# Two-layer adjacency attention on graph pairs with split half-precision products

A Trainium2 kernel in raw Bass, and a series of changes to it. Each change is traced through the code, then its result is given.

The kernel works on pairs of graphs, 512 tokens each, in a software pipeline: turn `s` projects pair `s`, runs the first layer's masked attention for pair `s - 1`, and runs the second layer's normalised relation product for pair `s - 2`. Every engine block walks the same list `PLAN`. Turns 0 and 1 and the last four are unrolled, and a `Fori` loop runs two turns per trip in between. The tensor engine multiplies fp16 high and low halves and transposes fp32 tiles into eight PSUM banks, the scalar engine makes the high halves, exponentials and squares, the vector engine makes the low halves except those of `v`, masks, scales and layer-norm statistics, and gpsimd does powers, residual adds and the low halves of `v`. Order between the engines comes from counting semaphores, and inside the turns nearly all awaited values are computed from `s` and the step index.

## The inputs

The reference program's inputs, by name, type and shape:

~~~text
x: float32 [64, 256, 512]
adj: float32 [256, 256]
L0_gnn_Wq: float32 [512, 512]
L0_gnn_bq: float32 [512]
L0_gnn_Wk: float32 [512, 512]
L0_gnn_bk: float32 [512]
L0_gnn_Wv: float32 [512, 512]
L0_gnn_bv: float32 [512]
L1_gnn_Wq: float32 [512, 512]
L1_gnn_Wk: float32 [512, 512]
L1_gnn_Wv: float32 [512, 512]
~~~

## The kernel

This version passes the check below.

~~~python
import concourse.bass as bass
from concourse import mybir
from contextlib import ExitStack
def adjacency_attention_two_layers(
    nc: bass.Bass,
    x: bass.AP,
    adj: bass.AP,
    wq0: bass.AP,
    bq0: bass.AP,
    wk0: bass.AP,
    bk0: bass.AP,
    wv0: bass.AP,
    bv0: bass.AP,
    wq1: bass.AP,
    wk1: bass.AP,
    wv1: bass.AP,
    out: bass.AP,
):
    fp32 = mybir.dt.float32
    fp16 = mybir.dt.float16
    ALU = mybir.AluOpType
    ACT = mybir.ActivationFunctionType
    GRAPHS, N, D = x.shape
    HEADS, HD = 8, 64
    P = 128
    PAIRS = GRAPHS // 2
    TOK = 2 * N
    TILES = TOK // P
    NT = N // P
    KT = D // P
    UNITS = 2 * HEADS
    EPS = 1e-5
    WS = 32.0
    QS = -WS * HD ** -0.5
    SCORE = -1.0 / (QS * WS * HD ** 0.5)
    MASK = 1.0e9 / SCORE
    SPLIT = ((0, 0), (0, 1), (1, 0))
    BIG = 3.0e38
    SLOTS = [("v", 0), ("v", 1), ("v", 2), ("v", 3), ("rq", 0), ("q", 0), ("rq", 1), ("k", 0),
             ("rq", 2), ("q", 1), ("rq", 3), ("k", 1), ("rv", 0), ("rel", 0), ("q", 2), ("rel", 1),
             ("k", 2), ("rv", 1), ("rv", 2), ("q", 3), ("rv", 3), ("k", 3),
             ("out", 0), ("out", 1), ("out", 2), ("out", 3)]
    SCORES_AT = [0, 1, 2, 3, 5, 6, 7, 8, 10, 11, 12, 13, 15, 16, 17, 18]
    EXTRA = {0: [("ht", c) for c in range(KT)], 4: [("rht", c) for c in range(KT)],
             14: [("rel_scale", 0)], 16: [("rel_scale", 1)],
             18: [("relt", 0)], 20: [("relt", 1)],
             9: [("ln0_stats", 0)], 11: [("ln0_scale", 0)], 12: [("ln0_apply", 0)],
             23: [("ln1_stats", 0)], 24: [("ln1_scale", 0)], 25: [("ln1_apply", 0)]}
    PLAN = [("turn", 0)]
    for at, big in enumerate(SLOTS):
        PLAN += EXTRA.get(at, [])
        if at in SCORES_AT:
            PLAN.append(("scores", SCORES_AT.index(at)))
        if at - 2 in SCORES_AT:
            PLAN.append(("probs_t", SCORES_AT.index(at - 2)))
        if at in SCORES_AT:
            PLAN.append(("exp", SCORES_AT.index(at)))
        PLAN.append(big)
        if at - 3 in SCORES_AT:
            u = SCORES_AT.index(at - 3)
            PLAN.append(("pv", u))
            if u % 4 == 3:
                PLAN.append(("norm", u // 4))
    PROJECT = [st for st in PLAN if st[0] in ("ht", "q", "k", "v")]
    RELATE = [st for st in PLAN if st[0] in ("rht", "rq", "rv", "rel", "relt", "out")]
    HALVED = [st for st in RELATE if st[0] in ("rht", "rq", "rv", "relt")]
    NPC, NRC, NRH = len(PROJECT), len(RELATE), len(HALVED)
    def unit(u):
        return u // 4, (u % 4) // 2, u % 2
    xv = x.rearrange("(n g) (t p) d -> n p (g t) d", g=2, p=P)
    ov = out.rearrange("(n g) (t p) d -> n p (g t) d", g=2, p=P)
    ctx = ExitStack()
    with ctx:
        def sb(name, shape, dt=fp32):
            return ctx.enter_context(nc.sbuf_tensor(name, shape, dt))
        def bank(name, shape):
            return ctx.enter_context(nc.psum_tensor(name, shape, fp32))
        def sem(name):
            return ctx.enter_context(nc.semaphore(name))
        wq = sb("wq", [P, 2, KT, D], fp16)
        wk = sb("wk", [P, 2, KT, D], fp16)
        wv = sb("wv", [P, 2, KT, D], fp16)
        wm = sb("wm", [P, 2, KT, D], fp16)
        wvt = sb("wvt", [P, 2, KT, D], fp16)
        bq = sb("bq", [P, KT])
        bk = sb("bk", [P, KT])
        bv = sb("bv", [P, D])
        ident = sb("ident", [P, P])
        adj_in = sb("adj_in", [P, NT, N])
        mask = sb("mask", [P, NT, N])
        adj_t = sb("adj_t", [P, NT, N])
        half = sb("half", [P, TILES])
        x_in = sb("x_in", [P, TILES, D])
        h0 = sb("h0", [P, TILES, D])
        h0t = sb("h0t", [P, 2, KT, TOK], fp16)
        q_st = sb("q_st", [P, KT, 2, TOK], fp16)
        k_st = sb("k_st", [P, KT, 2, 2, TOK], fp16)
        v_sum = sb("v_sum", [P, 2, D])
        v = sb("v", [P, 2, 2, TILES, D], fp16)
        x_res = sb("x_res", [P, 2, TILES, D])
        masked = sb("masked", [P, 2, NT, N])
        neg_max = sb("neg_max", [P, 2, NT])
        probs = sb("probs", [P, 2, NT, N])
        row_sum = sb("row_sum", [P, 2, TILES, 2])
        row_inv = sb("row_inv", [P, 2, TILES, 2])
        probs_t = sb("probs_t", [P, 2, 2, NT, N], fp16)
        attn = sb("attn", [P, 2, TILES * 2, HD])
        h1 = sb("h1", [P, TILES, D])
        h1t = sb("h1t", [P, 2, KT, TOK], fp16)
        rq = sb("rq", [P, 2, KT, TOK], fp16)
        rv = sb("rv", [P, 2, TILES, D], fp16)
        rel = sb("rel", [P, 2, NT, N])
        rel_n = sb("rel_n", [P, 2, NT, N])
        rel_t = sb("rel_t", [P, 2, 2, NT, N], fp16)
        squares = sb("squares", [P, 2, NT, N])
        sq_sum = sb("sq_sum", [P, 2, NT])
        sq_pow = sb("sq_pow", [P, 2, NT])
        sq_work = sb("sq_work", [P, NT])
        rel_inv = sb("rel_inv", [P, 2, NT])
        result = sb("result", [P, 2, D])
        stats = sb("stats", [P, 2, TILES, 6])
        moments = sb("moments", [P, 2, TILES, 2])
        var = sb("var", [P, 2, TILES])
        guess = sb("guess", [P, 2, TILES])
        ln_work = sb("ln_work", [P, 2, TILES])
        rstd = sb("rstd", [P, 2, TILES])
        shift = sb("shift", [P, 2, TILES])
        S = [bank(f"S{i}", [P, NT, N]) for i in range(2)]
        PT = bank("PT", [P, NT, N])
        O = bank("O", [P, TILES * 2, HD])
        PB = [bank(f"PB{i}", [P, TOK]) for i in range(2)]
        RB = [bank(f"RB{i}", [P, TOK]) for i in range(2)]
        x_loaded = sem("x_loaded")
        res_loaded = [sem(f"res_loaded{i}") for i in range(2)]
        w_loaded = [sem(f"w_loaded{i}") for i in range(6)]
        small_loaded = sem("small_loaded")
        adj_loaded = sem("adj_loaded")
        k_doubled = [sem(f"k_doubled{m}") for m in range(KT)]
        stored = [sem(f"stored{i}") for i in range(2)]
        consts_ready = sem("consts_ready")
        ident_zero = sem("ident_zero")
        w_high = sem("w_high")
        w_low = sem("w_low")
        scaled = sem("scaled")
        setup_product = sem("setup_product")
        setup_high = sem("setup_high")
        setup_done = sem("setup_done")
        p_product = sem("p_product")
        p_high = sem("p_high")
        p_done = sem("p_done")
        v_low = sem("v_low")
        scored = sem("scored")
        maxed = sem("maxed")
        exped = sem("exped")
        transposed = sem("transposed")
        pt_high = sem("pt_high")
        pt_low = sem("pt_low")
        summed = sem("summed")
        inverted = sem("inverted")
        normed = sem("normed")
        residual = sem("residual")
        settled = sem("settled")
        r_product = sem("r_product")
        r_high = sem("r_high")
        r_done = sem("r_done")
        squared = sem("squared")
        rel_guess = sem("rel_guess")
        rel_steps = sem("rel_steps")
        rel_scale = sem("rel_scale")
        rel_normed = sem("rel_normed")
        ln_steps = [sem(f"ln_steps{i}") for i in range(2)]
        ln_var = [sem(f"ln_var{i}") for i in range(2)]
        ln_guess = [sem(f"ln_guess{i}") for i in range(2)]
        ln_scale = [sem(f"ln_scale{i}") for i in range(2)]
        ln_done = [sem(f"ln_done{i}") for i in range(2)]
        block = ctx.enter_context(nc.Block())
        def need(eng, semaphore, value):
            if not (isinstance(value, int) and value <= 0):
                eng.wait_ge(semaphore, value)
        def stages(s, last):
            if not isinstance(s, int):
                return True, True, True, True, True
            return s < last, 1 <= s <= last, s >= 2, s + 1 < last, s + 2 < last
        def turns(eng, turn, between):
            turn(0, 0)
            between()
            turn(1, 1)
            with eng.Fori(0, (PAIRS - 4) // 2) as i:
                for odd in range(2):
                    turn(2 * i + 2 + odd, odd)
            for s in range(PAIRS - 2, PAIRS + 2):
                turn(s, s % 2)
        @block.sync
        def _(sp):
            sp.dma_start(x_in[:, :, :], xv[0]).then_inc(x_loaded, 16)
            stage = [x_res[:, 0, :, :], x_res[:, 1, :, :], h1[:, :, :]]
            for n, w in enumerate((wq0, wk0, wv0)):
                sp.dma_start(stage[n], w.rearrange("(t p) n -> p t n", p=P)).then_inc(w_loaded[n], 16)
            sp.dma_start(adj_in[:, :, :], adj.rearrange("(t p) n -> p t n", p=P)).then_inc(adj_loaded, 16)
            for n, w in enumerate((wq1, wk1, wv1)):
                sp.wait_ge(w_low, n + 1)
                sp.dma_start(stage[n], w.rearrange("(t p) n -> p t n", p=P)).then_inc(w_loaded[3 + n], 16)
            sp.wait_ge(ln_done[0], 1)
            sp.dma_start(x_in[:, :, :], xv[1]).then_inc(x_loaded, 16)
            def between():
                sp.wait_ge(setup_done, 2 * KT + 1)
            def turn(s, odd):
                project, attend, relate, ln0, load = stages(s, PAIRS)
                a, l = s - 1, s - 2
                par = 1 - odd
                for kind, n in PLAN:
                    if kind == "turn" and attend:
                        if relate:
                            need(sp, r_done, NRC * l)
                        sp.dma_start(x_res[:, par, :, :], xv[a]).then_inc(res_loaded[par], 16)
                    elif kind == "k" and project:
                        sp.wait_ge(p_done, NPC * s + PROJECT.index(("k", n)) + 1)
                        for e in range(2):
                            own, other = slice(e * HD, (e + 1) * HD), slice((1 - e) * HD, (2 - e) * HD)
                            sp.dma_start(k_st[other, n, e, :, :], k_st[own, n, e, :, :]).then_inc(k_doubled[n], 16)
                    elif kind == "ln0_apply" and load:
                        sp.wait_ge(ln_done[0], s + 2)
                        sp.dma_start(x_in[:, :, :], xv[s + 2]).then_inc(x_loaded, 16)
                    elif kind == "out" and relate:
                        sp.wait_ge(r_done, NRC * l + RELATE.index(("out", n)) + 1)
                        sp.dma_start(ov[l][:, n, :], result[:, n % 2, :]).then_inc(stored[n % 2], 16)
            turns(sp, turn, between)
            for i in range(2):
                sp.wait_ge(stored[i], 16 * PAIRS * TILES // 2)
        @block.gpsimd
        def _(pool):
            nc.gpsimd.memset(ident[:, :], 0.0).then_inc(ident_zero, 1)
            nc.gpsimd.memset(half[:, :], -0.5).then_inc(consts_ready, 1)
            pool.wait_ge(ident_zero, 1)
            nc.gpsimd.affine_select(out=ident[:, :], in_=ident[:, :], compare_op=ALU.not_equal, fill=1.0,
                                    base=0, pattern=[[-1, P]], channel_multiplier=1).then_inc(consts_ready, 1)
            pool.wait_ge(consts_ready, 2)
            def ln_power(layer, count):
                pool.wait_ge(ln_var[layer], count)
                nc.gpsimd.tensor_tensor(guess[:, layer, :], var[:, layer, :], half[:, :],
                                        ALU.pow).then_inc(ln_guess[layer], 1)
            ln_power(0, 1)
            def turn(s, odd):
                project, attend, relate, ln0, _ = stages(s, PAIRS)
                a, l = s - 1, s - 2
                par = 1 - odd
                for kind, n in PLAN:
                    if kind == "v" and project:
                        pool.wait_ge(p_high, NPC * s + PROJECT.index(("v", n)) + 1)
                        nc.gpsimd.tensor_tensor(v[:, odd, 1, n, :], v_sum[:, n % 2, :], v[:, odd, 0, n, :],
                                                ALU.subtract).then_inc(v_low, 1)
                    elif kind == "ln0_scale" and ln0:
                        ln_power(0, s + 2)
                    elif kind == "ln1_scale" and attend:
                        ln_power(1, a + 1)
                    elif kind == "norm" and attend:
                        if n == 0:
                            pool.wait_ge(res_loaded[par], 8 * (a - par) + 16)
                        pool.wait_ge(normed, KT * a + n + 1)
                        cols = x_res[:, par, :, n * P:(n + 1) * P]
                        nc.gpsimd.tensor_tensor(cols, cols,
                                                attn[:, n % 2, :, :].rearrange("p (t e) d -> p t (e d)", e=2),
                                                ALU.add).then_inc(residual, 1)
                    elif kind == "rel" and relate:
                        pool.wait_ge(squared, 2 * l + n + 1)
                        nc.gpsimd.tensor_tensor(sq_pow[:, n, :], sq_sum[:, n, :], half[:, 0:NT],
                                                ALU.pow).then_inc(rel_guess, 1)
                        pool.wait_ge(rel_scale, 2 * l + n + 1)
                        need(pool, r_product, NRC * l)
                        nc.gpsimd.tensor_tensor(rel_n[:, n, :, :], rel[:, n, :, :],
                                                rel_inv[:, n, :].unsqueeze(2).broadcast_to([P, NT, N]),
                                                ALU.mult).then_inc(rel_normed, 1)
            turns(pool, turn, lambda: None)
        @block.scalar
        def _(act):
            act.dma_start(bq[:, :], bq0.rearrange("(m p) -> p m", p=P),
                          allow_slow_non_contiguous=True).then_inc(small_loaded, 16)
            act.dma_start(bk[:, :], bk0.rearrange("(m p) -> p m", p=P),
                          allow_slow_non_contiguous=True).then_inc(small_loaded, 16)
            act.dma_start(bv[:, :], bv0.partition_broadcast(P)).then_inc(small_loaded, 16)
            stage = [x_res[:, 0, :, :], x_res[:, 1, :, :], h1[:, :, :]]
            for n, (w, scale) in enumerate(((wq, QS), (wk, WS), (wv, WS))):
                act.wait_ge(w_loaded[n], 16)
                nc.scalar.activation(w[:, 0, :, :], stage[n], ACT.Copy, scale=scale).then_inc(w_high, 1)
            def ln_apply(layer, src, dst, count):
                act.wait_ge(ln_scale[layer], count)
                for t in range(TILES):
                    ins = nc.scalar.activation(dst[:, t, :], src[:, t, :], ACT.Identity,
                                               scale=rstd[:, layer, t:t + 1], bias=shift[:, layer, t:t + 1])
                ins.then_inc(ln_done[layer], 1)
            ln_apply(0, x_in[:, :, :], h0, 1)
            act.wait_ge(scaled, 1)
            def between():
                for n in range(2 * KT):
                    act.wait_ge(setup_product, n + 1)
                    dst = (wm if n < KT else wvt)[:, 0, n % KT, :]
                    nc.scalar.activation(dst, S[n % 2][:, :, :], ACT.Copy, scale=WS).then_inc(setup_high, 1)
            def turn(s, odd):
                project, attend, relate, ln0, _ = stages(s, PAIRS)
                a, l = s - 1, s - 2
                par = 1 - odd
                for kind, n in PLAN:
                    if kind in ("ht", "q", "k") and project:
                        c = PROJECT.index((kind, n))
                        act.wait_ge(p_product, NPC * s + c + 1)
                        src = PB[c % 2]
                        if kind == "ht":
                            nc.scalar.activation(h0t[:, 0, n, :], src[:, :], ACT.Relu).then_inc(p_high, 1)
                            continue
                        if attend:
                            act.wait_ge(scored, UNITS * a + 4 * n + 4)
                        for e in range(2):
                            own = slice(e * HD, (e + 1) * HD)
                            dst = q_st[own, n, e, :] if kind == "q" else k_st[own, n, e, 0, :]
                            bias = (bq if kind == "q" else bk)[own, n:n + 1]
                            ins = nc.scalar.activation(dst, src[own, :], ACT.Identity, bias=bias)
                        ins.then_inc(p_high, 1)
                    elif kind == "v" and project:
                        if attend:
                            need(act, summed, UNITS * a)
                        act.wait_ge(p_done, NPC * s + PROJECT.index(("v", n)) + 1)
                        nc.scalar.activation(v[:, odd, 0, n, :], v_sum[:, n % 2, :], ACT.Copy).then_inc(p_high, 1)
                    elif kind == "exp" and attend:
                        m, g, e = unit(n)
                        act.wait_ge(maxed, UNITS * a + n + 1)
                        need(act, transposed, UNITS * a + n - 1 if n else UNITS * a)
                        if n % 4 == 0:
                            need(act, normed, KT * a + m - 1 if m else KT * a)
                        for i in range(NT):
                            ins = nc.scalar.activation(probs[:, n % 2, i, :], masked[:, n % 2, i, :], ACT.Exp,
                                                       bias=neg_max[:, n % 2, i:i + 1], scale=-1.0,
                                                       accum_out=row_sum[:, m % 2, g * NT + i, e:e + 1])
                        ins.then_inc(exped, 1)
                    elif kind == "probs_t" and attend:
                        act.wait_ge(transposed, UNITS * a + n + 1)
                        need(act, summed, UNITS * a + n - 1 if n else UNITS * a)
                        nc.scalar.activation(probs_t[:, n % 2, 0, :, :], PT[:, :, :], ACT.Copy).then_inc(pt_high, 1)
                    elif kind in ("rht", "rq", "rv", "relt") and relate:
                        c = RELATE.index((kind, n))
                        act.wait_ge(r_product, NRC * l + c + 1)
                        dst = {"rht": h1t[:, 0, n % KT, :], "rq": rq[:, 0, n % KT, :], "rv": rv[:, 0, n % TILES, :],
                               "relt": rel_t[:, n % 2, 0, :, :].rearrange("p t n -> p (t n)")}[kind]
                        nc.scalar.activation(dst, RB[c % 2][:, :],
                                             ACT.Relu if kind == "rht" else ACT.Copy).then_inc(r_high, 1)
                    elif kind == "rel" and relate:
                        act.wait_ge(r_done, NRC * l + RELATE.index(("rel", n)) + 1)
                        for i in range(NT):
                            ins = nc.scalar.activation(squares[:, n, i, :], rel[:, n, i, :], ACT.Square,
                                                       accum_out=sq_sum[:, n, i:i + 1])
                        ins.then_inc(squared, 1)
                    elif kind == "ln0_apply" and ln0:
                        act.wait_ge(p_product, NPC * s + KT)
                        ln_apply(0, x_in[:, :, :], h0, s + 2)
                    elif kind == "ln1_apply" and attend:
                        if relate:
                            act.wait_ge(r_product, NRC * l + KT)
                        ln_apply(1, x_res[:, par, :, :], h1, a + 1)
            turns(act, turn, between)
        @block.vector
        def _(dve):
            def settle():
                dve.sem_inc(settled, 1)
            def refine(value, y, work, result_, done, steps, base):
                nc.vector.tensor_tensor(work, y, value, ALU.mult).then_inc(steps, 1)
                dve.wait_ge(steps, base + 1)
                nc.vector.tensor_tensor(work, work, y, ALU.mult).then_inc(steps, 1)
                dve.wait_ge(steps, base + 2)
                nc.vector.tensor_scalar(work, work, -0.5, 1.5, ALU.mult, ALU.add).then_inc(steps, 1)
                dve.wait_ge(steps, base + 3)
                nc.vector.tensor_tensor(result_, y, work, ALU.mult).then_inc(done, 1)
            LN_STEPS = 6
            def ln_stats(layer, src, count):
                base = LN_STEPS * (count - 1)
                for t in range(TILES):
                    ins = nc.vector.bn_stats(stats[:, layer, t, :], src[:, t, :])
                ins.then_inc(ln_steps[layer], 1)
                dve.wait_ge(ln_steps[layer], base + 1)
                settle()
                for t in range(TILES):
                    ins = nc.vector.bn_aggr(moments[:, layer, t, :], stats[:, layer, t, :])
                ins.then_inc(ln_steps[layer], 1)
                dve.wait_ge(ln_steps[layer], base + 2)
                nc.vector.tensor_scalar(var[:, layer, :], moments[:, layer, :, 1], EPS, None,
                                        ALU.add).then_inc(ln_var[layer], 1)
            def ln_scales(layer, count):
                base = LN_STEPS * (count - 1)
                dve.wait_ge(ln_guess[layer], count)
                refine(var[:, layer, :], guess[:, layer, :], ln_work[:, layer, :], rstd[:, layer, :],
                       ln_steps[layer], ln_steps[layer], base + 2)
                dve.wait_ge(ln_steps[layer], base + LN_STEPS)
                nc.vector.scalar_tensor_tensor(shift[:, layer, :], moments[:, layer, :, 0], -1.0,
                                               rstd[:, layer, :], ALU.mult, ALU.mult).then_inc(ln_scale[layer], 1)
            dve.wait_ge(x_loaded, 16)
            ln_stats(0, x_in[:, :, :], 1)
            stage = [x_res[:, 0, :, :], x_res[:, 1, :, :], h1[:, :, :]]
            for n, (w, scale) in enumerate(((wq, QS), (wk, WS), (wv, WS))):
                dve.wait_ge(w_high, n + 1)
                nc.vector.scalar_tensor_tensor(w[:, 1, :, :].rearrange("p t n -> p (t n)"),
                                               stage[n].rearrange("p t n -> p (t n)"), scale,
                                               w[:, 0, :, :].rearrange("p t n -> p (t n)"),
                                               ALU.mult, ALU.subtract).then_inc(w_low, 1)
                if n == 0:
                    ln_scales(0, 1)
            dve.wait_ge(small_loaded, 48)
            for b, scale in ((bq, QS), (bk, WS), (bv, WS)):
                ins = nc.vector.tensor_scalar(b[:, :], b[:, :], scale, None, ALU.mult)
            dve.wait_ge(adj_loaded, 16)
            nc.vector.tensor_scalar(mask[:, :, :], adj_in[:, :, :], 0.0, MASK,
                                    ALU.is_equal, ALU.mult).then_inc(scaled, 1)
            dve.wait_ge(scaled, 1)
            def between():
                for n in range(2 * KT):
                    dve.wait_ge(setup_high, n + 1)
                    w = (wm if n < KT else wvt)
                    nc.vector.scalar_tensor_tensor(w[:, 1, n % KT, :], S[n % 2][:, :, :].rearrange("p t n -> p (t n)"),
                                                   WS, w[:, 0, n % KT, :], ALU.mult, ALU.subtract).then_inc(setup_done, 1)
                dve.wait_ge(setup_product, 2 * KT + 1)
                nc.vector.tensor_copy(adj_t[:, :, :], S[0][:, :, :]).then_inc(setup_done, 1)
            def turn(s, odd):
                project, attend, relate, ln0, _ = stages(s, PAIRS)
                a, l = s - 1, s - 2
                par = 1 - odd
                for kind, n in PLAN:
                    if kind == "ht" and project:
                        c = PROJECT.index((kind, n))
                        dve.wait_ge(p_high, NPC * s + c + 1)
                        nc.vector.scalar_tensor_tensor(h0t[:, 1, n, :], PB[c % 2][:, :], 0.0, h0t[:, 0, n, :],
                                                       ALU.max, ALU.subtract).then_inc(p_done, 1)
                    elif kind in ("q", "k") and project:
                        c = PROJECT.index((kind, n))
                        dve.wait_ge(p_high, NPC * s + c + 1)
                        for e in range(2):
                            own, other = slice(e * HD, (e + 1) * HD), slice((1 - e) * HD, (2 - e) * HD)
                            if kind == "q":
                                hi, lo, b = q_st[own, n, e, :], q_st[other, n, e, :], bq
                            else:
                                hi, lo, b = k_st[own, n, e, 0, :], k_st[own, n, e, 1, :], bk
                            ins = nc.vector.scalar_tensor_tensor(lo, PB[c % 2][own, :], b[own, n:n + 1], hi,
                                                                 ALU.add, ALU.subtract)
                        ins.then_inc(p_done, 1)
                    elif kind == "v" and project:
                        c = PROJECT.index((kind, n))
                        dve.wait_ge(p_product, NPC * s + c + 1)
                        need(dve, v_low, TILES * s + n - 1 if n else TILES * s)
                        nc.vector.tensor_tensor(v_sum[:, n % 2, :], PB[c % 2][:, :], bv[:, :],
                                                ALU.add).then_inc(p_done, 1)
                    elif kind == "scores" and attend:
                        dve.wait_ge(scored, UNITS * a + n + 1)
                        need(dve, exped, UNITS * a + n - 1 if n else UNITS * a)
                        settle()
                        for i in range(NT):
                            ins = nc.vector.tensor_tensor_reduce(
                                out=masked[:, n % 2, i, :], in0=S[n % 2][:, i, :], in1=mask[:, i, :],
                                scale=SCORE, scalar=BIG, op0=ALU.add, op1=ALU.min,
                                accum_out=neg_max[:, n % 2, i:i + 1])
                        ins.then_inc(maxed, 1)
                    elif kind == "probs_t" and attend:
                        dve.wait_ge(pt_high, UNITS * a + n + 1)
                        nc.vector.tensor_tensor(probs_t[:, n % 2, 1, :, :], PT[:, :, :], probs_t[:, n % 2, 0, :, :],
                                                ALU.subtract).then_inc(pt_low, 1)
                    elif kind == "norm" and attend:
                        dve.wait_ge(summed, UNITS * a + 4 * n + 4)
                        nc.vector.reciprocal(row_inv[:, n % 2, :, :], row_sum[:, n % 2, :, :]).then_inc(inverted, 1)
                        dve.wait_ge(inverted, KT * a + n + 1)
                        need(dve, residual, KT * a + n - 1 if n else KT * a)
                        inv = row_inv[:, n % 2, :, :].rearrange("p t e -> p (t e)")
                        nc.vector.scalar_tensor_tensor(attn[:, n % 2, :, :], O[:, :, :], 1.0 / WS,
                                                       inv.unsqueeze(2).broadcast_to([P, TILES * 2, HD]),
                                                       ALU.mult, ALU.mult).then_inc(normed, 1)
                    elif kind in ("rht", "rq", "rv", "relt") and relate:
                        c = RELATE.index((kind, n))
                        dve.wait_ge(r_high, NRH * l + HALVED.index((kind, n)) + 1)
                        hi, lo = {"rht": (h1t[:, 0, n % KT, :], h1t[:, 1, n % KT, :]),
                                  "rq": (rq[:, 0, n % KT, :], rq[:, 1, n % KT, :]),
                                  "rv": (rv[:, 0, n % TILES, :], rv[:, 1, n % TILES, :]),
                                  "relt": (rel_t[:, n % 2, 0, :, :].rearrange("p t n -> p (t n)"),
                                           rel_t[:, n % 2, 1, :, :].rearrange("p t n -> p (t n)"))}[kind]
                        if kind == "rht":
                            nc.vector.scalar_tensor_tensor(lo, RB[c % 2][:, :], 0.0, hi,
                                                           ALU.max, ALU.subtract).then_inc(r_done, 1)
                        else:
                            nc.vector.tensor_tensor(lo, RB[c % 2][:, :], hi, ALU.subtract).then_inc(r_done, 1)
                    elif kind == "rel" and relate:
                        c = RELATE.index((kind, n))
                        dve.wait_ge(r_product, NRC * l + c + 1)
                        need(dve, rel_normed, 2 * l)
                        nc.vector.tensor_tensor(rel[:, n, :, :], RB[c % 2][:, :].rearrange("p (t n) -> p t n", t=NT),
                                                adj_t[:, :, :], ALU.mult).then_inc(r_done, 1)
                    elif kind == "out" and relate:
                        c = RELATE.index((kind, n))
                        dve.wait_ge(r_product, NRC * l + c + 1)
                        need(dve, stored[n % 2], 16 * (2 * l + n // 2))
                        nc.vector.scalar_tensor_tensor(result[:, n % 2, :], RB[c % 2][:, :], 1.0 / WS,
                                                       x_res[:, odd, n, :], ALU.mult, ALU.add).then_inc(r_done, 1)
                    elif kind == "rel_scale" and relate:
                        dve.wait_ge(rel_guess, 2 * l + n + 1)
                        refine(sq_sum[:, n, :], sq_pow[:, n, :], sq_work[:, :], rel_inv[:, n, :], rel_scale,
                               rel_steps, 6 * l + 3 * n)
                    elif kind == "ln0_stats" and ln0:
                        dve.wait_ge(x_loaded, 16 * (s + 2))
                        ln_stats(0, x_in[:, :, :], s + 2)
                    elif kind == "ln0_scale" and ln0:
                        ln_scales(0, s + 2)
                    elif kind == "ln1_stats" and attend:
                        dve.wait_ge(residual, KT * (a + 1))
                        ln_stats(1, x_res[:, par, :, :], a + 1)
                    elif kind == "ln1_scale" and attend:
                        ln_scales(1, a + 1)
            turns(dve, turn, between)
        @block.tensor
        def _(pe):
            def product(dst, left, right, pairs):
                for n, (i, j) in enumerate(pairs):
                    ins = nc.tensor.matmul(dst, left(i), right(j), start=(n == 0), stop=(n == len(pairs) - 1))
                return ins
            over_features = [((h1_, k), (h2_, k)) for k in range(KT) for h1_, h2_ in SPLIT]
            def col(n, size=P):
                return slice(n * size, (n + 1) * size)
            pe.wait_ge(consts_ready, 2)
            def between():
                for n in range(2 * KT + 1):
                    need(pe, setup_done, n - 1)
                    if n < KT:
                        if n == 0:
                            pe.wait_ge(w_loaded[3], 16)
                            pe.wait_ge(w_loaded[4], 16)
                        for k in range(KT):
                            ins = nc.tensor.matmul(S[n % 2][:, :, :].rearrange("p t n -> p (t n)"),
                                                   x_res[:, 0, k, col(n)], x_res[:, 1, k, :],
                                                   start=(k == 0), stop=(k == KT - 1))
                    elif n < 2 * KT:
                        if n == KT:
                            pe.wait_ge(w_loaded[5], 16)
                        flat = S[n % 2][:, :, :].rearrange("p t n -> p (t n)")
                        for k in range(KT):
                            ins = nc.tensor.transpose(flat[:, col(k)], h1[:, k, col(n - KT)], ident[:, :])
                    else:
                        pe.wait_ge(adj_loaded, 16)
                        for i in range(NT):
                            for j in range(NT):
                                ins = nc.tensor.transpose(S[0][:, i, col(j)], adj_in[:, j, col(i)], ident[:, :])
                    ins.then_inc(setup_product, 1)
                pe.wait_ge(setup_done, 2 * KT + 1)
            def turn(s, odd):
                project, attend, relate, _, _ = stages(s, PAIRS)
                a, l = s - 1, s - 2
                par = 1 - odd
                for kind, n in PLAN:
                    if kind in ("ht", "q", "k", "v") and project:
                        c = PROJECT.index((kind, n))
                        dst = PB[c % 2]
                        need(pe, p_done, NPC * s + c - 1)
                        if kind == "ht":
                            if n == 0:
                                pe.wait_ge(ln_done[0], s + 1)
                            for t in range(TILES):
                                ins = nc.tensor.transpose(dst[:, col(t)], h0[:, t, col(n)], ident[:, :])
                        elif kind == "v":
                            if n == 0:
                                if isinstance(s, int) and s == 0:
                                    pe.wait_ge(w_low, 3)
                                pe.wait_ge(p_done, NPC * s + KT)
                            ins = product(dst[:, :], lambda i: h0t[:, i[0], i[1], col(n)],
                                          lambda j: wv[:, j[0], j[1], :], over_features)
                        else:
                            w = wq if kind == "q" else wk
                            ins = product(dst[:, :], lambda i: w[:, i[0], i[1], col(n)],
                                          lambda j: h0t[:, j[0], j[1], :], over_features)
                        ins.then_inc(p_product, 1)
                    elif kind == "scores" and attend:
                        m, g, e = unit(n)
                        if n % 4 == 0:
                            pe.wait_ge(k_doubled[m], 32 * (a + 1))
                        need(pe, maxed, UNITS * a + n - 1 if n else UNITS * a)
                        for i in range(NT):
                            ins = product(S[n % 2][:, i, :], lambda _: q_st[:, m, e, col(g * NT + i)],
                                          lambda h: k_st[:, m, e, h, col(g, N)], [(0, 0), (0, 1)])
                        ins.then_inc(scored, 1)
                    elif kind == "probs_t" and attend:
                        pe.wait_ge(exped, UNITS * a + n + 1)
                        need(pe, pt_low, UNITS * a + n)
                        for i in range(NT):
                            for j in range(NT):
                                ins = nc.tensor.transpose(PT[:, j, col(i)], probs[:, n % 2, i, col(j)], ident[:, :])
                        ins.then_inc(transposed, 1)
                    elif kind == "pv" and attend:
                        m, g, e = unit(n)
                        if n == 0:
                            pe.wait_ge(v_low, TILES * (a + 1))
                        if n % 4 == 0:
                            need(pe, normed, KT * a + m)
                        pe.wait_ge(pt_low, UNITS * a + n + 1)
                        for i in range(NT):
                            ins = product(O[:, (g * NT + i) * 2 + e, :],
                                          lambda k: probs_t[:, n % 2, k[0], k[1], col(i)],
                                          lambda k: v[:, par, k[0], g * NT + k[1], col(2 * m + e, HD)],
                                          [((h1_, j), (h2_, j)) for j in range(NT) for h1_, h2_ in SPLIT])
                        ins.then_inc(summed, 1)
                    elif kind in ("rht", "rq", "rv", "rel", "relt", "out") and relate:
                        c = RELATE.index((kind, n))
                        dst = RB[c % 2]
                        need(pe, r_done, NRC * l + c - 1 if c else NRC * l)
                        if kind == "rht":
                            if n == 0:
                                pe.wait_ge(ln_done[1], l + 1)
                            for t in range(TILES):
                                ins = nc.tensor.transpose(dst[:, col(t)], h1[:, t, col(n)], ident[:, :])
                        elif kind == "rq":
                            if n == 0:
                                pe.wait_ge(r_done, NRC * l + KT)
                            ins = product(dst[:, :], lambda i: wm[:, i[0], i[1], col(n)],
                                          lambda j: h1t[:, j[0], j[1], :], over_features)
                        elif kind == "rv":
                            ins = product(dst[:, :], lambda i: h1t[:, i[0], i[1], col(n)],
                                          lambda j: wvt[:, j[0], j[1], :], over_features)
                        elif kind == "rel":
                            if n == 0:
                                pe.wait_ge(r_done, NRC * l + RELATE.index(("rq", KT - 1)) + 1)
                            for i in range(NT):
                                ins = product(dst[:, col(i, N)], lambda k: rq[:, k[0], k[1], col(n * NT + i)],
                                              lambda k: h1t[:, k[0], k[1], col(n, N)], over_features)
                        elif kind == "relt":
                            pe.wait_ge(rel_normed, 2 * l + n + 1)
                            for j in range(NT):
                                for i in range(NT):
                                    ins = nc.tensor.transpose(dst[:, j * N + i * P:j * N + (i + 1) * P],
                                                              rel_n[:, n, i, col(j)], ident[:, :])
                        else:
                            if n == 0:
                                pe.wait_ge(r_done, NRC * l + c)
                            g, i = n // NT, n % NT
                            ins = product(dst[:, :], lambda k: rel_t[:, g, k[0], k[1], col(i)],
                                          lambda k: rv[:, k[0], g * NT + k[1], :],
                                          [((h1_, j), (h2_, j)) for j in range(NT) for h1_, h2_ in SPLIT])
                        ins.then_inc(r_product, 1)
            turns(pe, turn, between)
_INS = ['x', 'adj', 'L0_gnn_Wq', 'L0_gnn_bq', 'L0_gnn_Wk', 'L0_gnn_bk', 'L0_gnn_Wv', 'L0_gnn_bv',
        'L1_gnn_Wq', 'L1_gnn_Wk', 'L1_gnn_Wv']
def kernel(**inputs):
    import numpy as _np
    import concourse.bacc as _bacc
    from concourse import mybir as _mybir
    from concourse.bass_utils import run_bass_kernel_spmd as _run
    nc = _bacc.Bacc("TRN2", target_bir_lowering=False, num_devices=1)
    arrays, args = {}, []
    for name in _INS:
        a = _np.ascontiguousarray(inputs[name])
        arrays[f"in_{name}_dram"] = a
        args.append(nc.dram_tensor(f"in_{name}_dram", a.shape, _mybir.dt.from_np(a.dtype), kind="ExternalInput").ap())
    shape = inputs['x'].shape
    args.append(nc.dram_tensor("out_0_dram", shape, _mybir.dt.float32, kind="ExternalOutput").ap())
    adjacency_attention_two_layers(nc, *args)
    r = _run(nc, [arrays], core_ids=[0])
    return r.results[0]["out_0_dram"]
~~~

## The check

Each version is built for the chip and then run in the instruction-level simulator with its race detector on. The run must end, and the outputs must be finite and agree with the reference within bounds. A version can fail by a data race (a PSUM bank conflict among them), a semaphore race, a deadlock, NaN or inf, wrong values, a read of memory that it has not written, or a refusal by the build. The simulator fills memory that was never written with NaN and refuses most reads of bytes that still belong to an earlier tile.

## Change 1, to the kernel above

~~~diff
--- before.py
+++ after.py
@@ -358,8 +358,6 @@
             turns(act, turn, between)
         @block.vector
         def _(dve):
-            def settle():
-                dve.sem_inc(settled, 1)
             def refine(value, y, work, result_, done, steps, base):
                 nc.vector.tensor_tensor(work, y, value, ALU.mult).then_inc(steps, 1)
                 dve.wait_ge(steps, base + 1)
@@ -374,8 +372,8 @@
                 for t in range(TILES):
                     ins = nc.vector.bn_stats(stats[:, layer, t, :], src[:, t, :])
                 ins.then_inc(ln_steps[layer], 1)
+                dve.wait_ge(x_loaded, 16)
                 dve.wait_ge(ln_steps[layer], base + 1)
-                settle()
                 for t in range(TILES):
                     ins = nc.vector.bn_aggr(moments[:, layer, t, :], stats[:, layer, t, :])
                 ins.then_inc(ln_steps[layer], 1)
@@ -445,9 +443,9 @@
                         nc.vector.tensor_tensor(v_sum[:, n % 2, :], PB[c % 2][:, :], bv[:, :],
                                                 ALU.add).then_inc(p_done, 1)
                     elif kind == "scores" and attend:
+                        dve.wait_ge(scaled, 1)
                         dve.wait_ge(scored, UNITS * a + n + 1)
                         need(dve, exped, UNITS * a + n - 1 if n else UNITS * a)
-                        settle()
                         for i in range(NT):
                             ins = nc.vector.tensor_tensor_reduce(
                                 out=masked[:, n % 2, i, :], in0=S[n % 2][:, i, :], in1=mask[:, i, :],
~~~

The vector engine's settle(), which incremented the semaphore settled after the waits in ln_stats and in the scores step, is removed, and a constant wait on x_loaded or scaled is placed before those waits. Two things are to be checked: whether the build can attach the loop-computed waits to bn_aggr and tensor_tensor_reduce, and whether x_loaded and scaled have always reached the awaited values by then.

In the `Fori` turns `s` is `2 * i + 2 + odd`, so `base + 1` and `UNITS * a + n + 1` are expressions in the loop index. The kernel already places such waits directly before Vector operations: `dve.wait_ge(x_loaded, 16 * (s + 2))` stands before `bn_stats`, and `need(dve, residual, ...)` stands before `scalar_tensor_tensor`. Semaphore readiness is a condition on any engine instruction, whatever its operation, so `bn_aggr` and `tensor_tensor_reduce` take their waits in that form. No line waits on `settled`, so dropping its increments drops no order. `bn_aggr` still follows `ln_steps`, and the reduce still follows `scored` and `exped`.

`x_loaded` only rises, by 16 per load of `x_in`, and `dve.wait_ge(x_loaded, 16)` precedes the first `ln_stats`. `scaled` gets its one increment from the write of `mask`, and `dve.wait_ge(scaled, 1)` precedes `turns(dve, turn, between)`, inside which every scores step lies. Both constants are reached before each added wait, so neither can block.

Verdict: it passes the check.

Result: the version passed the check.

## Change 2, on top of change 1

~~~diff
--- before.py
+++ after.py
@@ -358,6 +358,8 @@
             turns(act, turn, between)
         @block.vector
         def _(dve):
+            def in_register(count):
+                return count if isinstance(count, int) else dve.snap(count)
             def refine(value, y, work, result_, done, steps, base):
                 nc.vector.tensor_tensor(work, y, value, ALU.mult).then_inc(steps, 1)
                 dve.wait_ge(steps, base + 1)
@@ -372,8 +374,9 @@
                 for t in range(TILES):
                     ins = nc.vector.bn_stats(stats[:, layer, t, :], src[:, t, :])
                 ins.then_inc(ln_steps[layer], 1)
+                step_count = in_register(base + 1)
                 dve.wait_ge(x_loaded, 16)
-                dve.wait_ge(ln_steps[layer], base + 1)
+                dve.wait_ge(ln_steps[layer], step_count)
                 for t in range(TILES):
                     ins = nc.vector.bn_aggr(moments[:, layer, t, :], stats[:, layer, t, :])
                 ins.then_inc(ln_steps[layer], 1)
@@ -443,9 +446,11 @@
                         nc.vector.tensor_tensor(v_sum[:, n % 2, :], PB[c % 2][:, :], bv[:, :],
                                                 ALU.add).then_inc(p_done, 1)
                     elif kind == "scores" and attend:
+                        product_count = in_register(UNITS * a + n + 1)
+                        free_count = in_register(UNITS * a + n - 1 if n else UNITS * a)
                         dve.wait_ge(scaled, 1)
-                        dve.wait_ge(scored, UNITS * a + n + 1)
-                        need(dve, exped, UNITS * a + n - 1 if n else UNITS * a)
+                        dve.wait_ge(scored, product_count)
+                        need(dve, exped, free_count)
                         for i in range(NT):
                             ins = nc.vector.tensor_tensor_reduce(
                                 out=masked[:, n % 2, i, :], in0=S[n % 2][:, i, :], in1=mask[:, i, :],
~~~

The counts awaited on ln_steps, scored and exped are computed first and, where they are not plain integers, put in a register by snap before the constant waits. Two things are to be checked: whether each snapped count equals the original expression in every turn of the Fori loop, and whether the waits just before bn_aggr and tensor_tensor_reduce can be built with those register values.

`in_register` returns a plain integer unchanged, so in the unrolled turns `need` still skips `free_count` when it is 0, as for `a = 0` with `n` 0 or 1. In the loop each `snap` stands in the body and is evaluated once per trip, while the index changes only at the back edge, after the last use. At `i = 0`, `odd = 0`, `s` is 2 and `a` is 1: for `n = 0` `product_count` is 17 and `free_count` is 16. Layer 0 has finished three earlier rounds of `ln_stats` and `ln_scales`, six `ln_steps` increments each, so `step_count` is 18 + 1 = 19. Each count equals the original expression.

`wait_ge` receives these values with the same semaphores in the same order, and `bn_aggr` and `tensor_tensor_reduce` follow them. A `snap` is register work and touches no buffer. At most two snapped counts are live in a scores step and one in `ln_stats`, and each is dead after its wait. The waits therefore build and hold the same operations.

Verdict: it passes the check.

Result: the version passed the check.

## Change 3, to the kernel above

~~~diff
--- before.py
+++ after.py
@@ -358,8 +358,10 @@
             turns(act, turn, between)
         @block.vector
         def _(dve):
+            settled = dve.alloc_register("settled")
+            dve.reg_mov(settled, 0)
             def settle():
-                dve.sem_inc(settled, 1)
+                dve.reg_add(settled, settled, 1)
             def refine(value, y, work, result_, done, steps, base):
                 nc.vector.tensor_tensor(work, y, value, ALU.mult).then_inc(steps, 1)
                 dve.wait_ge(steps, base + 1)
~~~

Inside the vector block the name settled becomes a register, set to zero at the start, and settle() adds one to it instead of incrementing a semaphore. Two things are to be checked: whether bn_aggr and tensor_tensor_reduce build and remain held by the waits that precede settle(), and whether rewriting the register settled inside the Fori loop leaves the other counts computed there correct.

In `ln_stats` the order is `dve.wait_ge(ln_steps[layer], base + 1)`, then `settle()`, then `bn_aggr`. In the scores step the waits on `scored` and `exped` come first, then `settle()`, then `tensor_tensor_reduce`. A wait, a semaphore operation and a register operation are all handled by the sequencer alone, and it reads its stream in order. `dve.reg_add(settled, settled, 1)` takes the place of the increment, so the sequencer passes the waits before it reaches the register add, and the add before the Vector operation. Both operations remain held. No line ever waited on the semaphore `settled`.

The register is written by `dve.reg_mov(settled, 0)` once and by `reg_add` in `settle()`. No other line reads it. The awaited counts, such as `LN_STEPS * (count - 1) + 1` and `UNITS * a + n + 1`, are built from the `Fori` index, `n` and constants. A count could go stale only if it were built from a register that is rewritten under it, and none is built from `settled`. The loop's counts stay correct.

Verdict: it passes the check.

Result: the version passed the check.

## Change 4, to the kernel above

~~~diff
--- before.py
+++ after.py
@@ -375,7 +375,6 @@
                     ins = nc.vector.bn_stats(stats[:, layer, t, :], src[:, t, :])
                 ins.then_inc(ln_steps[layer], 1)
                 dve.wait_ge(ln_steps[layer], base + 1)
-                settle()
                 for t in range(TILES):
                     ins = nc.vector.bn_aggr(moments[:, layer, t, :], stats[:, layer, t, :])
                 ins.then_inc(ln_steps[layer], 1)
~~~

The call to settle() between the ln_steps wait and the bn_aggr instructions in ln_stats is removed, and the call in the scores step stays. Two things are to be checked: whether the wait at base + 1 can be built directly before bn_aggr when base comes from the loop index, and whether all bn_stats writes to stats are complete before bn_aggr reads them.

`base` is `LN_STEPS * (count - 1)`, and inside the loop `count` is `s + 2` or `a + 1`, so `base + 1` depends on the index. The same engine already has waits of this form directly before Vector operations: `dve.wait_ge(x_loaded, 16 * (s + 2))` before `bn_stats`, and `dve.wait_ge(ln_steps[layer], base + 2)` before `tensor_scalar`. The removed call only raised `settled`, which no line awaits. The wait can stand directly before `bn_aggr`.

Each `ln_stats` with its `ln_scales` adds six to `ln_steps`: one by `bn_stats`, one by `bn_aggr`, three inside `refine` and one by its last product. Before an `ln_stats` the value is exactly `base`, so `base + 1` is reached only by the increment on the fourth `bn_stats`. The Trainium skill's page "PSUM — Partial Sum Buffer" says that the VectorE queue is a strict FIFO and that an increment on an engine instruction fires at its completion. The fourth `bn_stats` comes behind the other three through one pipeline, so all four slices of `stats` are written when `bn_aggr` reads them.

Verdict: it passes the check.

Result: the version passed the check.

## Change 5, to the kernel above

~~~diff
--- before.py
+++ after.py
@@ -445,9 +445,9 @@
                         nc.vector.tensor_tensor(v_sum[:, n % 2, :], PB[c % 2][:, :], bv[:, :],
                                                 ALU.add).then_inc(p_done, 1)
                     elif kind == "scores" and attend:
+                        dve.wait_ge(scaled, 1)
                         dve.wait_ge(scored, UNITS * a + n + 1)
                         need(dve, exped, UNITS * a + n - 1 if n else UNITS * a)
-                        settle()
                         for i in range(NT):
                             ins = nc.vector.tensor_tensor_reduce(
                                 out=masked[:, n % 2, i, :], in0=S[n % 2][:, i, :], in1=mask[:, i, :],
~~~

In the scores step settle() is removed and a wait for scaled to reach 1 is added before the waits on scored and exped; ln_stats keeps its settle(). Two things are to be checked: whether the build accepts the loop-computed exped wait directly before tensor_tensor_reduce, and whether scaled has reached 1 whenever the scores step runs.

In a scores step the last wait is `need(dve, exped, UNITS * a + n - 1 if n else UNITS * a)`, which depends on the `Fori` index through `a`. In the `norm` step of the same engine, `need(dve, residual, KT * a + n - 1 if n else KT * a)` already stands directly before `scalar_tensor_tensor`. Semaphore readiness is a condition on any engine instruction, so the same call can stand directly before `tensor_tensor_reduce`. Where the count is an integer not above 0, `need` emits nothing and the wait on `scored` is the last one. The waits still cover what the step shares with other engines: `scored` for the product in `S[n % 2]`, and `exped` for the reuse of `masked[:, n % 2, :, :]` two units later. No line awaits `settled`, so its lost increments hold nobody up.

`scaled` has one increment, on the `tensor_scalar` that writes `mask`, and no line lowers it. `dve.wait_ge(scaled, 1)` stands on the same engine before `turns(dve, turn, between)`, and scores steps run only inside `turn` with `s` at least 1. The value is already 1 each time, so the added wait passes at once.

Verdict: it passes the check.

Result: the version passed the check.

## Change 6, on top of change 1

~~~diff
--- before.py
+++ after.py
@@ -112,7 +112,7 @@
         rel = sb("rel", [P, 2, NT, N])
         rel_n = sb("rel_n", [P, 2, NT, N])
         rel_t = sb("rel_t", [P, 2, 2, NT, N], fp16)
-        squares = sb("squares", [P, 2, NT, N])
+        squares = sb("squares", [P, N])
         sq_sum = sb("sq_sum", [P, 2, NT])
         sq_pow = sb("sq_pow", [P, 2, NT])
         sq_work = sb("sq_work", [P, NT])
@@ -159,7 +159,6 @@
         inverted = sem("inverted")
         normed = sem("normed")
         residual = sem("residual")
-        settled = sem("settled")
         r_product = sem("r_product")
         r_high = sem("r_high")
         r_done = sem("r_done")
@@ -345,7 +344,7 @@
                     elif kind == "rel" and relate:
                         act.wait_ge(r_done, NRC * l + RELATE.index(("rel", n)) + 1)
                         for i in range(NT):
-                            ins = nc.scalar.activation(squares[:, n, i, :], rel[:, n, i, :], ACT.Square,
+                            ins = nc.scalar.activation(squares[:, :], rel[:, n, i, :], ACT.Square,
                                                        accum_out=sq_sum[:, n, i:i + 1])
                         ins.then_inc(squared, 1)
                     elif kind == "ln0_apply" and ln0:
@@ -372,7 +371,6 @@
                 for t in range(TILES):
                     ins = nc.vector.bn_stats(stats[:, layer, t, :], src[:, t, :])
                 ins.then_inc(ln_steps[layer], 1)
-                dve.wait_ge(x_loaded, 16)
                 dve.wait_ge(ln_steps[layer], base + 1)
                 for t in range(TILES):
                     ins = nc.vector.bn_aggr(moments[:, layer, t, :], stats[:, layer, t, :])
@@ -443,7 +441,6 @@
                         nc.vector.tensor_tensor(v_sum[:, n % 2, :], PB[c % 2][:, :], bv[:, :],
                                                 ALU.add).then_inc(p_done, 1)
                     elif kind == "scores" and attend:
-                        dve.wait_ge(scaled, 1)
                         dve.wait_ge(scored, UNITS * a + n + 1)
                         need(dve, exped, UNITS * a + n - 1 if n else UNITS * a)
                         for i in range(NT):
~~~

The constant waits on x_loaded and scaled and the unused semaphore settled are removed, and squares shrinks to one [P, N] buffer that every Square activation writes. Two things are to be checked: whether successive writes to squares are ordered and its contents never read, and whether the loop-computed waits build directly before bn_aggr and tensor_tensor_reduce.

With `NT` = 2, a `rel` step issues two `ACT.Square` activations, for `i` = 0 and `i` = 1. In the version it starts from they write `squares[:, n, i, :]`, which are different slices. Now both write `squares[:, :]`, the same 256 columns. `act.wait_ge(r_done, ...)` stands only before the first, and `ins.then_inc(squared, 1)` hangs only on the second. Nothing is raised by the first or awaited before the second. The Trainium skill's page "ScalarE: Activation LUTs" states that back-to-back ACTIVATEs overlap by about 93 ns, so issue order does not finish the first write before the second begins. These are two unordered writes to the same bytes, a data race, met in the first `rel` step.

No line reads `squares`, and the sums go to separate columns `sq_sum[:, n, i:i + 1]`. A chip's results would not be harmed, but the detector's rule is broken.

The waits before `bn_aggr` and `tensor_tensor_reduce` are ordinary `wait_ge` calls, like the one on `x_loaded` before `bn_stats`. They build and hold, which leaves the race on `squares` to decide.

Verdict: it fails with a data race.

Result: the version failed with a data race.

~~~text
RaceCondition: Single-core race (core 0)
WRITE(squares) without proper synchronization with prior op WRITE(squares) which is Activation instruction #190, but this WRITE is only synchronized with Activation instructions through #187.
Prior Instruction I-1069 : ACT Activation wait:S[r_done]>=R[Activation_tmp_1066] out=[dt.float32@squares_set:[[256, 128], [1, 256]], dt.float32@sq_sum_set:[[4, 128], [1, 1]]] in=[dt.float32@rel_set:[[1024, 128], [1, 256]], 0, 1, 0] func=ActivationFunctionType.Square 
Current Instruction I-1070 : ACT Activation out=[dt.float32@squares_set:[[256, 128], [1, 256]], dt.float32@sq_sum_set+1:[[4, 128], [1, 1]]] in=[dt.float32@rel_set+256:[[1024, 128], [1, 256]], 0, 1, 0] func=ActivationFunctionType.Square  update:S[squared]++1
~~~

## Change 7, on top of change 5

~~~diff
--- before.py
+++ after.py
@@ -445,7 +445,6 @@
                         nc.vector.tensor_tensor(v_sum[:, n % 2, :], PB[c % 2][:, :], bv[:, :],
                                                 ALU.add).then_inc(p_done, 1)
                     elif kind == "scores" and attend:
-                        dve.wait_ge(scaled, 1)
                         dve.wait_ge(scored, UNITS * a + n + 1)
                         need(dve, exped, UNITS * a + n - 1 if n else UNITS * a)
                         for i in range(NT):
~~~

The wait for scaled to reach 1 is removed from the vector engine's scores step, which leaves the waits on scored and exped directly before tensor_tensor_reduce. Two things are to be checked: whether the mask write is ordered before every read of mask in that step, and whether those loop-computed waits can be built directly before tensor_tensor_reduce.

`mask` is written by one instruction, the `tensor_scalar` that carries `.then_inc(scaled, 1)`. The next statement on the same engine is `dve.wait_ge(scaled, 1)`, and `turns(dve, turn, between)` comes after it. The increment fires when the write is complete, so the vector stream does not go on to any turn before then. Every read of `mask` is `in1=mask[:, i, :]` in the scores step, on the vector engine, inside `turn`. No later line writes `mask`. The removed wait asked for a value that this earlier wait had already seen, so the order stands without it.

The scores step keeps `dve.wait_ge(scored, UNITS * a + n + 1)` and `need(dve, exped, ...)`, both unchanged. The kernel has the same pattern in the `norm` step, where a wait on `inverted` and a `need` on `residual`, both computed from `a`, stand directly before `scalar_tensor_tensor`. A semaphore condition belongs to the instruction stream and not to one operation, so `tensor_tensor_reduce` can follow these waits. It still starts after the tensor engine's product and after the exponentials that free its half of `masked`.

Verdict: it passes the check.

Result: the version passed the check.
